# A change to a kernel

A Trainium2 kernel in raw Bass. Each change is traced through the code before it is run; then its result is given, and at the end why.

## The inputs

The reference program's inputs, by name, type and shape:

~~~text
L0_attn_x: float32 [2, 2048, 256]
L0_attn_Wq_w: float32 [256, 256]
L0_attn_Wq_b: float32 [256]
L0_attn_Wk_w: float32 [256, 256]
L0_attn_Wk_b: float32 [256]
L0_attn_Wv_w: float32 [256, 256]
L0_attn_Wv_b: float32 [256]
L0_attn_convq_w: float32 [256, 256, 3]
L0_attn_convq_b: float32 [256]
L0_attn_convk_w: float32 [256, 256, 3]
L0_attn_convk_b: float32 [256]
L0_attn_qproj_w: float32 [256, 512]
L0_attn_qproj_b: float32 [256]
L0_attn_kproj_w: float32 [256, 512]
L0_attn_kproj_b: float32 [256]
L0_attn_tau1_w: float32 [512, 1, 3]
L0_attn_tau1_b: float32 [512]
L0_attn_tau2_w: float32 [16, 512, 1]
L0_attn_tau2_b: float32 [16]
L0_attn_del1_w: float32 [512, 1, 3]
L0_attn_del1_b: float32 [512]
L0_attn_del2_w: float32 [16, 512, 1]
L0_attn_del2_b: float32 [16]
L0_attn_out_w: float32 [256, 256]
L0_attn_out_b: float32 [256]
L0_ffn_weight: float32 [256, 256]
L0_ffn_bias: float32 [256]
L0_ffn_delta_w: float32 [256, 8]
L0_ffn_delta_act: float32 [1]
~~~

## The kernel

This version passes the check below. Parts that the changes do not touch are left out, as marked.

~~~python
from contextlib import ExitStack
import concourse.bass as bass
from concourse import mybir
F32 = mybir.dt.float32
I32 = mybir.dt.int32
F32R = mybir.dt.float32r
BF16 = mybir.dt.bfloat16
ALU = mybir.AluOpType
ACT = mybir.ActivationFunctionType
AX = mybir.AxisListType
P = 128
NB, L, D = 2, 2048, 256
H, DK = 16, 16
CT = D // P
TAPS = 3
LP = L + TAPS - 1
CH = 512
NQ = L // CH
NCHUNK = NB * NQ
TT = CH // P
HG = 4
NG = NB * H // HG
NIT = NG * NQ
KT = L // P
HALF = P // 2
HH = HG // 2
K_PARTS = (0, 0, 1)
Q_PARTS = (0, 1, 0)
TERMS = len(K_PARTS)
# ... lines 30 to 35 left out
BLOCK = 32
NBLK = D // BLOCK
# ... lines 38 to 43 left out
def chain(eng, sem, base=0):
    count = [0]
    def link(instruction):
        count[0] += 1
        instruction.then_inc(sem, 1)
        eng.wait_ge(sem, base + count[0])
    link.count = count
# ... lines 51 to 55 left out
def quantise(nc, link, v, x, n, work, scratch, small, factor):
    p2, sc, rs = small
    blocks = lambda t: t.rearrange("p n (k e) -> p (n k) e", e=BLOCK)
    wide = lambda t: t.unsqueeze(2).broadcast_to([P, n * NBLK, BLOCK])
    link(nc.vector.tensor_reduce(p2, blocks(x), AX.X, ALU.max, apply_absolute_value=True))
# ... lines 61 to 74 left out
def layer_kernel(nc, t, out):
# ... lines 76 to 83 left out
    with ExitStack() as top:
        def sb(ctx, name, shape, dt=F32):
            return ctx.enter_context(nc.sbuf_tensor(name, shape, dt))
        def sem(name):
            return top.enter_context(nc.semaphore(name))
        ps = top.enter_context(nc.psum_tensor("ps", [P, 8, CH], F32))
# ... lines 90 to 92 left out
        ident_f = sb(top, "ident_f", [P, P])
        bv_bc = sb(top, "bv_bc", [P, D])
# ... lines 95 to 99 left out
        def group_load(eng, g, done, cols=slice(0, L)):
            b, h0 = g // (H // HG), g % (H // HG) * HG
            for n in range(GROUP_DMAS):
# ... lines 103 to 105 left out
                if r < 2 * TERMS:
                    dst, src, parts = (k_set, k_parts, K_PARTS) if r < TERMS else (q_set, q_parts, Q_PARTS)
                    r %= TERMS
                    eng.dma_start(dst[base + DK * r:base + DK * (r + 1), g % 2, :, cols].bitcast(F32),
                                  src[parts[r], b, heads, :, cols].rearrange("h d l -> d h l")).then_inc(done, 16)
                else:
                    eng.dma_start(k_set[base + ROW_AUG:base + ROW_AUG + 2, g % 2, :, cols].bitcast(F32),
                                  delta_parts[:, b, heads, cols]).then_inc(done, 16)
        loads_of = lambda groups: 16 * GROUP_DMAS * (NQ + groups - 1)
        UNITS = HH * TT * NQ
# ... lines 116 to 121 stand in the diff
                items.append((j, u))
                if u == DEFER - 1 and j > 0:
# ... lines 124 to 131 stand in the diff
        s_bank = lambda s: 4 + 2 * (s % 2)
        mx = sb(top, "mx", [P, 2, 2, HH, TT, NQ])
        s_full, s_free = sem("s_full"), sem("s_free")
# ... lines 135 to 137 left out
        def s_unit(pe, s):
            j, u = items[s]
            if s >= 2:
                pe.wait_ge(s_free, s - 1)
            g, lo = j // NQ, j % NQ * CH
            if u == 0 and j % NQ == 0:
                pe.wait_ge(group_loaded, loads_of(g + 1))
            qt, jh, kc = u // (HH * NQ), u // NQ % HH, u % NQ
            for half in range(2):
                r = rows_of(half, K_S)
                last = nc.tensor.matmul(ps[:, s_bank(s) + half, :], q_set[r, g % 2, jh, lo + qt * P:lo + (qt + 1) * P],
                                        k_set[r, g % 2, jh, kc * CH:(kc + 1) * CH], start=True, stop=True)
            last.then_inc(s_full, 1)
        def max_unit(dve, s):
            j, u = items[s]
            dve.wait_ge(s_full, s + 1)
            qt, jh, kc = u // (HH * NQ), u // NQ % HH, u % NQ
            b0 = s_bank(s)
            nc.vector.tensor_reduce(mx[:, j % 2, :, jh, qt, kc], ps[:, b0:b0 + 2, :], AX.X, ALU.max).then_inc(s_free, 1)
# ... lines 157 to 159 left out
        m_p = sb(early, "m_p", [P, 2, 2, CT, TAPS, D], F32R)
        wv_t = sb(early, "wv_t", [P, CT, D])
        wv_p = sb(early, "wv_p", [P, 2, CT, D], F32R)
# ... lines 163 to 221 left out
        with nc.Block() as block:
            @block.sync
            def _(sp):
                def store_parts(dst, src, n, o, done):
                    b, lo = n // NQ, n % NQ * CH
                    sp.dma_start(dst[:, b, 2 * HG * o:2 * HG * (o + 1), :, lo:lo + CH].rearrange("t h d l -> (h d) t l"),
                                 src[:, o].bitcast(F32)).then_inc(done, 16)
# ... lines 229 to 239 left out
                for n in range(NCHUNK):
# ... lines 241 to 250 left out
                    for o in range(CT):
                        src = tau_rows[b, 2 * HG * o:2 * HG * (o + 1), lo:lo + CH].unsqueeze(1).broadcast_to([2 * HG, DK, CH])
                        sp.dma_start(tau_r[:, o], src).then_inc(tau_loaded, 16)
# ... lines 254 to 266 left out
                sp.wait_ge(k_stored, 16 * CT * NCHUNK)
                sp.wait_ge(q_stored, 16 * CT * NCHUNK)
                sp.wait_ge(d_stored, 16 * NCHUNK)
                sp.wait_ge(group_loaded, loads_of(1))
            @block.gpsimd
            def _(pool):
                nc.gpsimd.memset(ident_f[:], 0.0).then_inc(ident_ready, 1)
# ... lines 274 to 283 left out
            def _(act):
# ... lines 285 to 326 left out
                for n in range(NCHUNK):
# ... lines 328 to 332 left out
                    nc.scalar.activation(td[32:32 + H, :], ps[32:32 + H, TD_BANK, :], ACT.Sigmoid, bias=pw_b[32:32 + H, :]).then_inc(td_ready, 1)
# ... lines 334 to 354 left out
            def _(dve):
# ... lines 356 to 371 left out
                def v_bias(n, v):
                    dve.wait_ge(v_full, 2 * n + v + 1)
                    if n == 0:
                        dve.wait_ge(ones_set, 3)
                    nc.vector.tensor_tensor(
                        v_all[:, n * TT + 2 * v:n * TT + 2 * v + 2, :, 0:DK], ps[:, V_BANK, :].rearrange("p (a h d) -> p a h d", a=2, h=H),
                        bv_bc[:].rearrange("p (h d) -> p h d", h=H).unsqueeze(1).broadcast_to([P, 2, H, DK]), ALU.add).then_inc(v_evac, 1)
# ... lines 379 to 390 left out
                def m_split(s, order):
                    for t_ in range(TAPS):
                        n = TAPS * order + t_
                        dve.wait_ge(m_full, n + 1)
                        src, parts = ps[:, 3 * order + t_, :].rearrange("p (c o) -> p c o", c=CT), [m_p[:, k, s, :, t_, :] for k in range(2)]
                        if s == 0:
                            high(nc.vector, parts[0], src).then_inc(m_out, 1)
                            dve.wait_ge(m_out, 2 * n + 1)
                            low(nc.vector, parts[1], src, parts[0]).then_inc(m_out, 1)
                        else:
                            nc.vector.tensor_scalar(parts[0], src, DK ** -0.5, None, ALU.mult).then_inc(m_out, 1)
                            dve.wait_ge(m_out, 2 * n + 1)
                            nc.vector.scalar_tensor_tensor(parts[1], src, DK ** -0.5, parts[0].bitcast(F32), ALU.mult, ALU.subtract).then_inc(m_out, 1)
                link = chain(dve, dve_chain)
                def side_bias_of(s, order):
# ... lines 406 to 414 left out
                    if s == 1:
                        last = nc.vector.tensor_scalar(bias, bias, DK ** -0.5, None, ALU.mult)
# ... lines 417 to 419 left out
                for order, s in enumerate((1, 0)):
                    for t_ in range(TAPS):
                        dve.wait_ge(d_full, TAPS * order + t_ + 1)
                        for c in range(CT):
                            src = ps[:, 3 * order + t_, D * c:D * (c + 1)]
                            if t_ == 1:
                                nc.vector.tensor_tensor(d_t[:, s, c, t_, :], src, proj[:, s, c, :], ALU.add).then_inc(d_out, 1)
                            else:
                                nc.vector.tensor_copy(d_t[:, s, c, t_, :], src).then_inc(d_out, 1)
# ... lines 429 to 440 left out
                    k_lows(0, o)
                def pre_max(n, place):
                    for s in pre_at.get((n, place), ()):
# ... lines 444 to 451 stand in the diff
                    if n > 0:
                        k_lows(n, 0)
                    if more:
                        tap(n + 1, 0, range(4, 8))
                    pre_max(n, 1)
                    if n > 0:
                        k_lows(n, 1)
# ... lines 459 to 464 stand in the diff
                        tap(n + 1, 2, range(4))
                    pre_max(n, 3)
                    v_bias(n, 1)
# ... lines 468 to 479 left out
            def _(pe):
                half = lambda n: ps[:, n // 2, (n % 2) * D:(n % 2 + 1) * D]
                for order, s in enumerate((1, 0)):
# ... lines 483 to 490 left out
                for order, s in enumerate((1, 0)):
# ... lines 492 to 508 left out
                def project(n, side, o, done):
                    terms = [(c, tap, k) for c in range(CT) for tap in range(TAPS) for k in THREE]
                    for m, (c, tap, (kw, kx_)) in enumerate(terms):
                        last = nc.tensor.matmul(ps[:, o, :], m_p[:, kw, side, c, tap, P * o:P * (o + 1)], x_p[:, n % 2, kx_, c, tap:tap + CH],
                                                start=(m == 0), stop=(m == len(terms) - 1))
                    last.then_inc(done, 1)
# ... lines 515 to 537 left out
                for n in range(NCHUNK):
# ... lines 539 to 553 left out
                    project(n, 0, 0, q_full)
# ... lines 555 to 560 left out
                    project(n, 0, 1, q_full)
                    pre_scores(n, 5)
                    if n + 1 < NCHUNK:
# ... lines 564 to 566 left out
        fw = sb(top, "fw", [P, CT, D])
        fw_p = sb(top, "fw_p", [P, 2, CT, D], F32R)
        wo_t = sb(top, "wo_t", [P, CT, D])
        ident_b = sb(top, "ident_b", [P, P], BF16)
        ones3 = sb(top, "ones3", [P, P], BF16)
        bias3 = sb(top, "bias3", [P, 2, 2, D], BF16)
        bias_in = sb(top, "bias_in", [P, 2, D])
        z = sb(top, "z", [P, NCHUNK, ZW])
        rz = sb(top, "rz", [P, NCHUNK, ZW])
        x_in = sb(top, "x_in", [P, 2, TT, D])
        v_first = v_all[:, 0:KT].rearrange("p k h w -> p (k h w)")
        a_t = [v_first[:, CT * CH * p:CT * CH * (p + 1)].rearrange("p (c q) -> p c q", c=CT) for p in range(2)]
# ... lines 579 to 592 stand in the diff
                sp.dma_start(z[:, n], z_rows[n].rearrange("g h (s e) -> (g h s) e", e=ZW)).then_inc(z_loaded[k], 16)
        def z_reciprocal(dve, k):
            lo, hi = Z_SETS[k]
            dve.wait_ge(z_loaded[k], 16 * (hi - lo))
            nc.vector.reciprocal(rz[:, lo:hi], z[:, lo:hi]).then_inc(z_ready, 1)
        def z_store(sp, k):
            sp.wait_ge(z_ready, k + 1)
            for n in range(*Z_SETS[k]):
                sp.dma_start(rz_rows[n].rearrange("g h (s e) -> (g h s) e", e=ZW), rz[:, n]).then_inc(z_stored[k], 16)
        def chunk_load(sp, n):
            p, k = n % 2, z_set_of(n)
            sp.dma_start(x_in[:, p], t["x"][n * CH:(n + 1) * CH, :].rearrange("(a p) d -> p a d", p=P)).then_inc(x_in_loaded[p], 16)
            for g in range(HG):
                i = n // NQ * (HG * NQ) + g * NQ + n % NQ
                half = slice(64 * (g % 2), 64 * (g % 2) + 64)
                src = att[i].rearrange("(h r) q -> h r q", h=HG)[:, 0:DK, :]
                sp.dma_start(a_t[p][half, g // 2, :], src).then_inc(a_loaded[p], 16)
            sp.wait_ge(z_stored[k], 16 * (Z_SETS[k][1] - Z_SETS[k][0]))
            for c in range(CT):
                src = rz_rows[n, 2 * c:2 * (c + 1)].rearrange("g h q -> (g h) q").unsqueeze(1).broadcast_to([2 * HG, DK, CH])
                sp.dma_start(r_t[p][:, c, :], src).then_inc(a_loaded[p], 16)
        with ExitStack() as s3:
            y = sb(s3, "y", [P, 2, TT, D])
            work = sb(s3, "work", [P, TT, D])
# ... lines 617 to 623 stand in the diff
            o_sb = sb(s3, "o_sb", [P, 2, TT, D])
            stats = sb(s3, "stats", [P, 2, 2, TT, 6])
            mv = sb(s3, "mv", [P, 2, 2, TT, 2])
            std = sb(s3, "std", [P, 2, 2, TT])
            rstd = sb(s3, "rstd", [P, 2, 2, TT])
            shift = sb(s3, "shift", [P, 2, 2, TT])
            small = [sb(s3, f"small{n}", [P, TT * NBLK]) for n in range(3)]
            fq_ready, chain_fw, fw_ready, chain_w = sem("fq_ready"), sem("chain_fw"), sem("fw_ready"), sem("chain_w")
            bias_cut, bias_ready, ident_cast = sem("bias_cut"), sem("bias_ready"), sem("ident_cast")
            o_full, t_full, f_full = sem("o_full"), sem("t_full"), sem("f_full")
            t_evac, xq_ready, y_ready, out_ready = sem("t_evac"), sem("xq_ready"), sem("y_ready"), sem("out_ready")
# ... lines 635 to 637 left out
            chain_norm = [sem(f"chain_norm{k}") for k in range(2)]
            chain_quant = sem("chain_quant")
            out_stored = [sem(f"out_stored{p}") for p in range(2)]
            tok = lambda bank0, a: ps[:, bank0 + a // 2, (a % 2) * D:(a % 2 + 1) * D]
            o_bank = lambda n: 4 + 2 * (n % 2) if n < EARLY else 4
            t_bank = lambda n: 6 + n % 2
            f_bank = lambda n: 2 * (n % 2)
# ... lines 645 to 651 left out
            cut_f = work[:, 0:2]
            ev = sb(s3, "ev", [P, CH])
            nm = sb(s3, "nm", [P, HG * TT])
            nm_pad = sb(s3, "nm_pad", [P, P], F32R)
            nm_parts = nm_pad[:, 0:2 * HG * TT].rearrange("p (h t q) -> p h t q", h=HG, t=2)
            nm_rows = sb(s3, "nm_rows", [2 * HG * TT, P], F32R)
# ... lines 658 to 663 left out
            att_stored = sem("att_stored")
            nm_max, nm_high = sem("nm_max"), sem("nm_high")
            pad_zero = sem("pad_zero")
            rows_set = sem("rows_set")
            ROWS_INC = 16 * HG
# ... lines 669 to 676 stand in the diff
            def rows_store(sp, j):
                sp.wait_ge(s_free, rows_at[j] + 1)
                g, lo = j // NQ, j % NQ * CH
                for h in range(HG):
                    row = HALF * (h // HH) + ROW_MAX
                    sp.dma_start(q_set[row:row + 2, g % 2, h % HH, lo:lo + CH].bitcast(F32).rearrange("t (a l) -> t a l", a=TT),
                                 nm_rows[h * 2 * TT:(h + 1) * 2 * TT, :].bitcast(F32)).then_inc(rows_set, 16)
# ... lines 684 to 691 stand in the diff
                            for c in range(CT):
                                for o in range(CT):
                                    last = nc.tensor.transpose(ps[:, s_bank(s), c * D + o * P:c * D + (o + 1) * P], w_quant[:, o, P * c:P * (c + 1)], ident_f[:])
                            last.then_inc(s_full, 1)
                            return
                        if u != "rows":
                            s_unit(pe, s)
                            return
                        pe.wait_ge(s_free, s - 1)
                        pe.wait_ge(nm_ready, j + 1)
                        nc.tensor.transpose(ps[:, s_bank(s), 0:P], nm_pad[:].bitcast(F32), ident_f[:]).then_inc(s_full, 1)
                    def st(x, jh):
                        i, kt = x // KT, x % KT
                        g, lo = i // NQ, i % NQ * CH
                        if kt == 0 and jh == 0:
                            pe.wait_ge(rows_set, ROWS_INC * (i + 1))
                        for half in range(2):
                            n = HG * x + HH * jh + half
# ... lines 710 to 712 left out
                            nc.tensor.matmul(ps[:, st_bank(n), :], k_set[r, g % 2, jh, kt * P:(kt + 1) * P],
                                             q_set[r, g % 2, jh, lo:lo + CH], start=True, stop=True).then_inc(st_full, 1)
                    def pv_half(i, kt, part):
                        x = KT * i + kt
                        if part == 0:
                            if kt == 0 and i > 0:
                                pe.wait_ge(att_evac, i)
                            if i % NQ == 0 and kt % 4 == 0:
                                pe.wait_ge(v_ready, 4 * (i // NQ) + kt // 4 + 1)
                            pe.wait_ge(e_ready, HG * (x + 1))
                        for h in range(HG):
                            last = nc.tensor.matmul(ps[32 * h:32 * (h + 1), 0, PVW * part:PVW * (part + 1)], v_grp[:, kt, h, :],
                                                    e[:, x % E_BUFS, h * CH + PVW * part:h * CH + PVW * (part + 1)],
                                                    start=(kt == 0 and part == 0), stop=(kt == KT - 1 and part == 1), skip_group_check=True)
# ... lines 727 to 748 stand in the diff
                        pe.wait_ge(xq_ready, n + 1)
                        if n >= 2:
                            pe.wait_ge(t_evac, 2 * n - 2)
                        else:
                            pe.wait_ge(y_ready, EARLY)
                        dst = ps[:, t_bank(n), :].bitcast(BF16)
                        for a in range(TT):
                            for c in range(CT):
                                col = (a * CT + c) * P
                                last = nc.tensor.transpose(dst[:, col:col + P], xq_of[n % 4][:, a, P * c:P * (c + 1)], ident_b[:])
                        last.then_inc(t_full, 1)
                    def linear(n):
                        if n == 0:
                            pe.wait_ge(att_evac, NIT)
                            pe.wait_ge(fw_ready, 1)
                            pe.wait_ge(e_ready, NIT * TILES)
                        if n >= 2:
                            pe.wait_ge(out_ready, n - 1)
# ... lines 767 to 773 stand in the diff
                            for c in range(CT):
                                for part in range(2):
                                    last = nc.tensor.matmul(tok(f_bank(n), a), xq_t[:, n % 2, a, c, :], fw_p[:, part, c, :], start=False,
                                                            stop=(c == CT - 1 and part == 1), skip_group_check=True)
                            if a % 2:
                                last.then_inc(f_full, 1)
                    for s in range(PRE, lead_in):
                        s_item(s)
                        for m in range(WARM):
                            for half in range(2):
                                r = rows_of(half, K_S)
                                nc.tensor.matmul(ps[:, st_bank(half), :], q_set[r, 0, 0, 0:P], k_set[r, 0, 0, 0:CH], start=True, stop=True)
                    for x in range(AHEAD):
                        for jh in range(HH):
# ... lines 788 to 795 stand in the diff
                            for jh in range(HH):
                                pv_half(i, k, jh)
                                if x + AHEAD < NIT * KT:
                                    st(x + AHEAD, jh)
# ... lines 800 to 815 stand in the diff
                        act.wait_ge(mean[k], n + 1)
                        nc.scalar.activation(std[:, k, n % 2], mv[:, k, n % 2, :, 1], ACT.Sqrt, bias=eps_col[:]).then_inc(root[k], 1)
                    def norm(k, n, bank0, dst, done):
# ... lines 819 to 826 stand in the diff
                    def finish(n):
                        if n >= 2:
                            act.wait_ge(out_stored[n % 2], 16 * (n // 2))
                        norm(1, n, f_bank(n), o_sb[:, n % 2], out_ready)
                    def turn(n):
                        for k in range(2):
                            act.wait_ge(t_full, n + 1)
                            if n >= 2:
                                act.wait_ge(f_full, 2 * n - 2)
                            nc.scalar.activation(xq_t[:, n % 2, 2 * k:2 * k + 2].rearrange("p a c q -> p (a c q)"),
                                                 ps[:, t_bank(n), :].bitcast(BF16)[:, 2 * k * D:2 * (k + 1) * D], ACT.Copy).then_inc(t_evac, 1)
                    def evacuate(i):
                        act.wait_ge(pv_done, KT * (i + 1))
                        if i > 0:
                            act.wait_ge(att_stored, 32 * i)
                        nc.scalar.activation(ev[:], ps[:, 0, :], ACT.Copy).then_inc(att_evac, 1)
                    for x in range(NIT * KT):
# ... lines 844 to 846 left out
                        for jh in range(HH):
                            for half in range(2):
                                n = HG * x + HH * jh + half
                                h = HH * half + jh
                                act.wait_ge(st_full, n + 1)
# ... lines 852 to 867 stand in the diff
                    nc.vector.memset(nm_pad[:].bitcast(F32), 0.0).then_inc(pad_zero, 1)
                    def run_items(first, last):
                        for s in range(first, last):
                            j, u = items[s]
                            if u == "ft":
                                dve.wait_ge(s_full, s + 1)
                                dve.wait_ge(fd_exp, 2)
                                link = chain(dve, chain_fw)
                                link(nc.vector.tensor_scalar(fw[:], ps[:, s_bank(s), :].rearrange("p (i o) -> p i o", i=CT), act_factor[:], 0.25, ALU.mult, ALU.mult))
                                nc.vector.engine_nop().then_inc(s_free, 1)
                                link(high(nc.vector, fw_p[:, 0], fw[:]))
                                low(nc.vector, fw_p[:, 1], fw[:], fw_p[:, 0]).then_inc(fw_ready, 1)
                                continue
                            if u == "rows":
                                dve.wait_ge(s_full, s + 1)
# ... lines 883 to 888 stand in the diff
                            if u == 0 and j >= 2:
                                dve.wait_ge(nm_max, j - 1)
                            max_unit(dve, s)
                            if u == UNITS - 1:
                                dve.wait_ge(s_free, s + 1)
                                if j > 0:
                                    dve.wait_ge(nm_ready, j)
                                nc.vector.tensor_reduce(nm[:], mx[:, j % 2].rearrange("p a j q c -> p (a j q) c"), AX.X, ALU.max, negate=True).then_inc(nm_max, 1)
                    W_STEP = 6
                    w_first = items.index(W_AT)
# ... lines 899 to 901 left out
                    dve.wait_ge(bias_ready, 1)
                    w_link = chain(dve, chain_w)
                    def link_and_run(instruction):
                        w_link(instruction)
                        run_items(cursor[0], cursor[0] + W_STEP)
                        cursor[0] += W_STEP
# ... lines 908 to 921 stand in the diff
                    def scale_shift(k, n):
# ... lines 923 to 929 stand in the diff
                    wide = lambda m: m.unsqueeze(2).broadcast_to([P, TT * NBLK, BLOCK])
# ... lines 931 to 942 stand in the diff
                        link(nc.vector.tensor_scalar(scr[:], scr[:], 1.0, 0.75 * 2.0**23, ALU.max, ALU.mult))
                    def rounds(n):
                        link(nc.vector.tensor_tensor(work[:], work[:], scr[:], ALU.add))
                        link(nc.vector.tensor_tensor(work[:], work[:], scr[:], ALU.subtract))
                        if n >= 4:
                            dve.wait_ge(t_full, n - 3)
                        nc.vector.tensor_tensor(blocks(xq_of[n % 4]), blocks(work[:]), wide(p2), ALU.mult).then_inc(xq_ready, 1)
                        dve.wait_ge(xq_ready, n + 1)
                    def normalised(n):
                        p = n % 2
                        dve.wait_ge(affine[0], n + 1)
# ... lines 954 to 976 stand in the diff
                            if n + 1 < EARLY:
# ... lines 978 to 989 stand in the diff
                    def refill(g, c):
                        b, h0 = g // (H // HG), g % (H // HG) * HG
                        nc.gpsimd.tensor_copy(v_grp[:, 4 * c:4 * (c + 1), :, 0:VW],
                                              v_all[:, b * KT + 4 * c:b * KT + 4 * (c + 1), h0:h0 + HG, :]).then_inc(v_ready, 1)
                    def split_max(j):
                        pool.wait_ge(nm_max, j + 1)
                        if j > 0:
                            pool.wait_ge(s_full, rows_at[j - 1] + 1)
# ... lines 998 to 1001 left out
                    def biases():
                        pool.wait_ge(ffn_loaded, 16 * 4)
                        link = chain(pool, bias_cut)
                        link(nc.gpsimd.memset(bias3[:], 0.0))
                        link(nc.gpsimd.memset(ones3[:], 0.0))
                        link(nc.gpsimd.tensor_copy(ident_b[:], ident_f[:]))
                        for k, row in enumerate((0, 32, 64)):
                            link(nc.gpsimd.memset(ones3[row:row + 1], 1.0))
                            for r in range(2):
                                link(nc.gpsimd.tensor_copy(bias3[row:row + 1, :, r], bias_in[row:row + 1]))
# ... lines 1012 to 1015 left out
                        pool.sem_inc(bias_ready, 1)
                    def normalise(n):
                        p = n % 2
                        pool.wait_ge(a_loaded[p], A_INC * (n // 2 + 1))
                        nc.gpsimd.tensor_tensor(a_t[p], a_t[p], r_t[p], ALU.mult).then_inc(a_norm, 1)
                    nc.gpsimd.memset(v_grp[:], 0.0).then_inc(v_zero, 1)
                    pool.wait_ge(v_zero, 1)
                    for c in range(4):
                        refill(0, c)
                    pool.wait_ge(pad_zero, 1)
                    split_max(0)
# ... lines 1027 to 1039 stand in the diff
                    def att_store(i):
                        sp.wait_ge(att_evac, i + 1)
                        sp.dma_start(att[i], ev[:]).then_inc(att_stored, 16)
                        n, g = i // (HG * NQ) * NQ + i % NQ, i // NQ % HG
                        sp.dma_start(z_rows[n, g], ev[DK:P:2 * DK, :]).then_inc(att_stored, 16)
                    def out_store(n):
# ... lines 1046 to 1052 stand in the diff
                    for k, name in enumerate(("bo", "bf")):
                        sp.dma_start(bias_in[:, k], t[name].partition_broadcast(P)).then_inc(ffn_loaded, 16)
                    rows_store(sp, 0)
                    for i in range(NIT):
                        g = i // NQ
                        if i % NQ == 0 and g < NG - 1:
# ... lines 1059 to 1062 left out
                        if i == Z_AT:
                            sp.wait_ge(att_stored, 32 * i)
                            z_load(sp, 0)
                        if i == Z_AT + 4:
                            z_store(sp, 0)
                        if i == Z_AT + 6:
# ... lines 1069 to 1090 stand in the diff
                        sp.wait_ge(out_stored[p], 16 * (NCHUNK // 2))
                    sp.wait_ge(rows_set, ROWS_INC * NIT)
                    sp.wait_ge(group_loaded, loads_of(NG))
def kernel(**inputs):
# ... lines 1095 to 1097 left out
    a = {k.removeprefix("L0_"): np.asarray(v) for k, v in inputs.items()}
# ... lines 1099 to 1101 left out
    arrays = {"x": x.reshape(NB * L, D), "x_t": x_t}
# ... lines 1103 to 1108 left out
    for k in ("tau", "del"):
        arrays[f"{k}1w"] = a[f"attn_{k}1_w"].reshape(D, 2, TAPS)
        arrays[f"{k}1b"] = a[f"attn_{k}1_b"].reshape(D, 2)
# ... lines 1112 to 1115 left out
    arrays = {f"in_{k}": np.ascontiguousarray(v) for k, v in arrays.items()}
    nc = bacc.Bacc("TRN2", target_bir_lowering=False, num_devices=1)
    t = {k[3:]: nc.dram_tensor(k, v.shape, mybir.dt.from_np(v.dtype), kind="ExternalInput").ap() for k, v in arrays.items()}
    out = nc.dram_tensor("out", (NB * L, D), F32, kind="ExternalOutput").ap()
# ... lines 1120 to 1122 left out
~~~

## The check

Each version is built for the chip and then run in the instruction-level simulator with its race detector on. The run must end, and the outputs must be finite and agree with the reference within bounds. A version can fail by a data race, a semaphore race, a deadlock, NaN or inf, wrong values, a read of memory that it has not written, or a refusal by the build. The simulator fills memory that was never written with NaN and refuses most reads of bytes that still belong to an earlier tile. The race detector takes semaphore waits and drains, with what follows from them, as order. Queue order serves between TensorE's matmuls and transposes, except in the row-tile case below; on another engine it does not order a compute instruction's write after an earlier compute instruction's read, whatever the distance. It also counts as data races, when nothing orders them, two engines on one PSUM bank and 32-partition quadrant, reads included; two matmuls from different row tiles of one tiling mode into one bank and quadrant; and two Pool instructions in which different Q7 cores both read or both write the same 16 partitions, the cores being counted from each operand's start partition. A wait on an engine's compute instruction covers its earlier compute instructions. Most reads of SBUF or PSUM bytes last written under another tensor's name are refused, padding included.

## Change 1, to the kernel above

~~~diff
--- before.py
+++ after.py
@@ -116,6 +116,7 @@
         LEAD = 12
         DEFER = 3
         W_AT, FT_AT = (22, 0), (25, UNITS // 2)
+        O_AT = {(27 + n, 8 * a + 5): ("o", n, a) for n in range(2) for a in range(TT)}
         items = []
         for j in range(NIT):
             for u in range(UNITS):
@@ -124,8 +125,11 @@
                     items.append((j - 1, "rows"))
                 if (j, u) == FT_AT:
                     items.append((j, "ft"))
+                if (j, u) in O_AT:
+                    items.append((j, O_AT[j, u]))
         items.append((NIT - 1, "rows"))
         rows_at = {j: s for s, (j, u) in enumerate(items) if u == "rows"}
+        o_at = {u[1:]: s for s, (j, u) in enumerate(items) if (j, u) in [(k[0], v) for k, v in O_AT.items()]}
         lead_in = items.index((1, LEAD))
         PER = UNITS + 1
         SLOTS = 2 * KT
@@ -444,8 +448,6 @@
                         max_unit(dve, s)
                 for n in range(NCHUNK):
                     more = n + 1 < NCHUNK
-                    if n == 0:
-                        v_bias(n, 0)
                     if more:
                         tap(n + 1, 0, range(4))
                     pre_max(n, 0)
@@ -459,6 +461,7 @@
                         v_bias(n, 0)
                     else:
                         side_bias_of(0, 1)
+                        v_bias(n, 0)
                     pre_max(n, 2)
                     if more:
                         split_low(n + 1)
@@ -579,14 +582,14 @@
         r_t = [v_first[:, CT * CH * (2 + p):CT * CH * (3 + p)].rearrange("p (c q) -> p c q", c=CT) for p in range(2)]
         v_second = v_all[:, KT:NB * KT].rearrange("p k h w -> p (k h w)")
         CD = TT * D
-        z_loaded = [sem(f"z_loaded{k}") for k in range(3)]
-        z_stored = [sem(f"z_stored{k}") for k in range(3)]
+        z_loaded = [sem(f"z_loaded{k}") for k in range(4)]
+        z_stored = [sem(f"z_stored{k}") for k in range(4)]
         z_ready = sem("z_ready")
         a_loaded = [sem(f"a_loaded{p}") for p in range(2)]
         x_in_loaded = [sem(f"x_in_loaded{p}") for p in range(2)]
         a_norm = sem("a_norm")
         A_INC = 16 * (HG + CT)
-        Z_SETS = ((0, NQ), (NQ, NCHUNK - 1), (NCHUNK - 1, NCHUNK))
+        Z_SETS = ((0, NQ), (NQ, NQ + 2), (NQ + 2, NQ + 3), (NQ + 3, NCHUNK))
         z_set_of = lambda n: next(k for k, (lo, hi) in enumerate(Z_SETS) if lo <= n < hi)
         def z_load(sp, k):
             for n in range(*Z_SETS[k]):
@@ -617,7 +620,7 @@
             scr = sb(s3, "scr", [P, TT, D])
             xq = sb(s3, "xq", [P, 2, TT, D], BF16)
             tiles = lambda flat: flat.rearrange("p (a d) -> p a d", a=TT)
-            y_of = [y[:, 0], y[:, 1]] + [tiles(v_second[:, CD * p:CD * (p + 1)]) for p in range(2)]
+            y_of = [y[:, 0], y[:, 1]] + [tiles(v_second[:, CD * p:CD * (p + 1)]) for p in (0, 1, 3)]
             xq_of = [xq[:, 0], xq[:, 1]] + [tiles(v_second[:, 2 * CD + CD // 2 * p:2 * CD + CD // 2 * (p + 1)].bitcast(BF16)) for p in range(2)]
             EARLY = 4
             xq_t = sb(s3, "xq_t", [P, 2, TT, CT, P], F32R)
@@ -669,8 +672,8 @@
             TILES = KT * HG
             Z_AT = NIT // NB
             LAST = (NIT - 1) * KT
-            PROJECT_AT = [LAST - 3, LAST - 3, LAST - 2, LAST - 2] + [LAST - 1 + m for m in range(3 * TT)]
-            ROOT_AT = {LAST + 1: 0, LAST + 5: 1, LAST + 10: 2}
+            PROJECT_AT = {x0 + a: (n, a) for n, x0 in ((2, LAST - 2), (3, LAST + 2), (4, LAST + 11)) for a in range(TT)}
+            ROOT_AT = {LAST - 1: (0, 1), LAST + 5: (2,), LAST + 9: (3,)}
             PVW = CH // 2
             WARM = 3
             st_bank = lambda n: 1 + n % ST_BUFS
@@ -684,8 +687,26 @@
             with nc.Block() as block:
                 @block.tensor
                 def _(pe):
+                    def block_of(dst, p, a):
+                        nc.tensor.matmul(dst, ones3[:], bias3[:, 0, 0, :], start=True, stop=False)
+                        nc.tensor.matmul(dst, ident_f[:], x_in[:, p, a, :], start=False, stop=False)
+                        for c in range(CT):
+                            last = nc.tensor.matmul(dst, a_t[p][:, c, P * a:P * (a + 1)], wo_t[:, c, :], start=False, stop=(c == CT - 1))
+                        return last
+                    def loaded(n):
+                        pe.wait_ge(x_in_loaded[n % 2], 16 * (n // 2 + 1))
+                        pe.wait_ge(a_norm, n + 1)
                     def s_item(s):
                         j, u = items[s]
+                        if isinstance(u, tuple):
+                            n, a = u[1:]
+                            pe.wait_ge(s_free, s - 1)
+                            if a == 0:
+                                loaded(n)
+                            if (n, a) == (0, 0):
+                                pe.wait_ge(bias_ready, 1)
+                            block_of(ps[:, s_bank(s), 0:D], n % 2, a).then_inc(s_full, 1)
+                            return
                         if u == "ft":
                             pe.wait_ge(s_free, s - 1)
                             pe.wait_ge(fq_ready, 1)
@@ -727,22 +748,13 @@
                         if part == 1:
                             last.then_inc(pv_done, 1)
                     def project(n, a):
-                        p = n % 2
                         if a == 0:
-                            pe.wait_ge(x_in_loaded[p], 16 * (n // 2 + 1))
-                            pe.wait_ge(a_norm, n + 1)
-                            if n == 0:
-                                pe.wait_ge(bias_ready, 1)
+                            loaded(n)
+                            if n < EARLY:
                                 pe.wait_ge(s_free, len(items))
-                            if 2 <= n <= EARLY:
-                                pe.wait_ge(y_ready, n - 1)
-                            if n > EARLY:
-                                pe.wait_ge(y_ready, n)
-                        dst = tok(o_bank(n), a)
-                        nc.tensor.matmul(dst, ones3[:], bias3[:, 0, 0, :], start=True, stop=False)
-                        nc.tensor.matmul(dst, ident_f[:], x_in[:, p, a, :], start=False, stop=False)
-                        for c in range(CT):
-                            last = nc.tensor.matmul(dst, a_t[p][:, c, P * a:P * (a + 1)], wo_t[:, c, :], start=False, stop=(c == CT - 1))
+                            else:
+                                pe.wait_ge(y_ready, 3 if n == EARLY else n)
+                        last = block_of(tok(o_bank(n), a), n % 2, a)
                         if a % 2:
                             last.then_inc(o_full, 1)
                     def transposed(n):
@@ -767,7 +779,7 @@
                         for k in range(2):
                             nc.tensor.matmul(ps[:, f_bank(n) + k, :], ones3[:], bias3[:, 1].rearrange("p r d -> p (r d)"), start=True, stop=False, skip_group_check=True)
                             for a in (2 * k, 2 * k + 1):
-                                nc.tensor.matmul(tok(f_bank(n), a), ident_f[:], y_of[n % 4][:, a, :], start=False, stop=False, skip_group_check=True)
+                                nc.tensor.matmul(tok(f_bank(n), a), ident_f[:], y_of[n % 5][:, a, :], start=False, stop=False, skip_group_check=True)
                         for a in range(TT):
                             if a % 2 == 0:
                                 pe.wait_ge(t_evac, 2 * n + a // 2 + 1)
@@ -788,8 +800,9 @@
                             st(x, jh)
                     issued = lead_in
                     for i in range(NIT):
-                        due = min(PER, len(items) - issued)
-                        slots = SLOTS if due == PER else SLOTS * 3 // 4
+                        goal = items.index((i + 2, LEAD)) if i + 2 < NIT else len(items) - 1
+                        due = goal - issued
+                        slots = SLOTS * 3 // 4 if i == NIT - 2 else SLOTS
                         first = issued
                         for k in range(KT):
                             x = KT * i + k
@@ -800,16 +813,16 @@
                                 while issued < first + min(due, due * (2 * k + jh + 1) // slots):
                                     s_item(issued)
                                     issued += 1
-                            for n in range(EARLY):
-                                for a in range(TT):
-                                    if x == PROJECT_AT[n * TT + a]:
-                                        project(n, a)
+                                if i == NIT - 2 and 2 * k + jh == slots:
+                                    s_item(len(items) - 1)
+                            if x in PROJECT_AT:
+                                project(*PROJECT_AT[x])
                     for n in range(NCHUNK):
                         transposed(n)
-                        if n + EARLY < NCHUNK:
+                        linear(n)
+                        if n + EARLY + 1 < NCHUNK:
                             for a in range(TT):
-                                project(n + EARLY, a)
-                        linear(n)
+                                project(n + EARLY + 1, a)
                 @block.scalar
                 def _(act):
                     def root_of(k, n):
@@ -819,8 +832,8 @@
                         p = n % 2
                         root_of(k, n)
                         act.wait_ge(affine[k], n + 1)
-                        if k == 0:
-                            act.wait_ge(f_full, 2 * n - 6)
+                        if k == 0 and n >= 5:
+                            act.wait_ge(f_full, 2 * n - 8)
                         for a in range(TT):
                             last = nc.scalar.activation(dst[:, a], tok(bank0, a), ACT.Identity, scale=rstd[:, k, p, a:a + 1], bias=shift[:, k, p, a:a + 1])
                         last.then_inc(done, 1)
@@ -852,16 +865,15 @@
                                 nc.scalar.activation(e[:, x % E_BUFS, h * CH:(h + 1) * CH], ps[:, st_bank(n), :], ACT.Exp).then_inc(e_ready, 1)
                             if i > 0 and kt == AHEAD - 1 and jh == 0:
                                 evacuate(i - 1)
-                        if x in ROOT_AT:
-                            root_of(0, ROOT_AT[x])
-                    root_of(0, 3)
+                        for n in ROOT_AT.get(x, ()):
+                            root_of(0, n)
                     evacuate(NIT - 1)
                     for n in range(NCHUNK):
                         turn(n)
                         if n >= 1:
                             finish(n - 1)
                         if n + EARLY < NCHUNK:
-                            norm(0, n + EARLY, o_bank(n + EARLY), y_of[n % 4], y_ready)
+                            norm(0, n + EARLY, o_bank(n + EARLY), y_of[(n + EARLY) % 5], y_ready)
                     finish(NCHUNK - 1)
                 @block.vector
                 def _(dve):
@@ -883,6 +895,11 @@
                                 if j > 0:
                                     dve.wait_ge(rows_set, j * ROWS_INC)
                                 nc.vector.tensor_copy(nm_rows[:], ps[0:2 * HG * TT, s_bank(s), 0:P]).then_inc(s_free, 1)
+                                continue
+                            if isinstance(u, tuple):
+                                n, a = u[1:]
+                                dve.wait_ge(s_full, s + 1)
+                                nc.vector.tensor_copy(y_of[n][:, a], ps[:, s_bank(s), 0:D]).then_inc(s_free, 1)
                                 continue
                             if (j, u) == (Z_AT + 3, 0):
                                 z_reciprocal(dve, 0)
@@ -908,14 +925,25 @@
                     quantise(nc, link_and_run, w_quant, fw[:], CT, work[:, 0:CT], scr[:, 0:CT], [m[:, 0:CT * NBLK] for m in small],
                              fd[:].rearrange("p a k -> p (a k)")).then_inc(fq_ready, 1)
                     run_items(cursor[0], len(items))
-                    def moments(k, n, full, bank0):
+                    moments_at = lambda k, n: 2 if (k, n) == (0, 1) else 2 * n + 1
+                    shift_at = lambda k, n: 3 if (k, n) == (0, 0) else 2 * n + 2
+                    def moments(k, n):
                         p = n % 2
                         for a in range(TT):
-                            if a % 2 == 0:
-                                dve.wait_ge(full, 2 * n + a // 2 + 1)
-                            last = nc.vector.bn_stats(stats[:, k, p, a], tok(bank0, a))
+                            if k == 1:
+                                if a % 2 == 0:
+                                    dve.wait_ge(f_full, 2 * n + a // 2 + 1)
+                                src = tok(f_bank(n), a)
+                            elif n < 2:
+                                dve.wait_ge(s_free, o_at[n, a] + 1)
+                                src = y_of[n][:, a]
+                            else:
+                                if a % 2 == 0:
+                                    dve.wait_ge(o_full, 2 * (n - 2) + a // 2 + 1)
+                                src = tok(o_bank(n), a)
+                            last = nc.vector.bn_stats(stats[:, k, p, a], src)
                         last.then_inc(chain_norm[k], 1)
-                        dve.wait_ge(chain_norm[k], 2 * n + 1)
+                        dve.wait_ge(chain_norm[k], moments_at(k, n))
                         for a in range(TT):
                             last = nc.vector.bn_aggr(mv[:, k, p, a], stats[:, k, p, a])
                         last.then_inc(mean[k], 1)
@@ -923,7 +951,7 @@
                         p = n % 2
                         dve.wait_ge(root[k], n + 1)
                         nc.vector.reciprocal(rstd[:, k, p], std[:, k, p]).then_inc(chain_norm[k], 1)
-                        dve.wait_ge(chain_norm[k], 2 * n + 2)
+                        dve.wait_ge(chain_norm[k], shift_at(k, n))
                         nc.vector.scalar_tensor_tensor(shift[:, k, p], mv[:, k, p, :, 0], -1.0, rstd[:, k, p], ALU.mult, ALU.mult).then_inc(affine[k], 1)
                     p2, sc, rs = (m[:] for m in small)
                     blocks = lambda m: m.rearrange("p n (k e) -> p (n k) e", e=BLOCK)
@@ -931,12 +959,12 @@
                     link = chain(dve, chain_quant)
                     def scales(n):
                         dve.wait_ge(y_ready, n + 1)
-                        link(nc.vector.tensor_reduce(p2, blocks(y_of[n % 4]), AX.X, ALU.max, apply_absolute_value=True))
+                        link(nc.vector.tensor_reduce(p2, blocks(y_of[n % 5]), AX.X, ALU.max, apply_absolute_value=True))
                         link(nc.vector.tensor_scalar(p2, p2, TINY, None, ALU.max))
                         link(nc.vector.tensor_scalar(p2.bitcast(I32), p2.bitcast(I32), EXPONENT, None, ALU.bitwise_and))
                         link(nc.vector.tensor_scalar(sc, p2, 0.25, act_factor[:], ALU.mult, ALU.mult))
                         link(nc.vector.reciprocal(rs, sc))
-                        link(nc.vector.tensor_tensor(blocks(work[:]), blocks(y_of[n % 4]), wide(rs), ALU.mult))
+                        link(nc.vector.tensor_tensor(blocks(work[:]), blocks(y_of[n % 5]), wide(rs), ALU.mult))
                     def steps(n):
                         link(nc.vector.tensor_scalar(work[:], work[:], 6.0, -6.0, ALU.min, ALU.max))
                         link(nc.vector.tensor_scalar(scr[:].bitcast(I32), work[:].bitcast(I32), EXPONENT, None, ALU.bitwise_and))
@@ -954,23 +982,30 @@
                         if n == 2:
                             dve.wait_ge(v_ready, 4 * NG)
                         for a in range(TT):
-                            last = nc.vector.tensor_scalar(y_of[n][:, a], tok(o_bank(n), a), rstd[:, 0, p, a:a + 1], shift[:, 0, p, a:a + 1], ALU.mult, ALU.add)
+                            src = y_of[n][:, a] if n < 2 else tok(o_bank(n), a)
+                            last = nc.vector.tensor_scalar(y_of[n][:, a], src, rstd[:, 0, p, a:a + 1], shift[:, 0, p, a:a + 1], ALU.mult, ALU.add)
                         last.then_inc(y_ready, 1)
-                    moments(0, 0, o_full, o_bank(0))
+                    z_reciprocal(dve, 1)
+                    moments(0, 0)
+                    moments(0, 1)
                     scale_shift(0, 0)
                     normalised(0)
                     for n in range(NCHUNK):
                         m = n - EARLY
                         if m >= 0:
-                            moments(1, m, f_full, f_bank(m))
+                            moments(1, m)
                         scales(n)
                         if m >= 0:
                             scale_shift(1, m)
                         steps(n)
-                        if n + 1 < NCHUNK:
-                            moments(0, n + 1, o_full, o_bank(n + 1))
-                        else:
-                            moments(1, EARLY, f_full, f_bank(EARLY))
+                        if 2 <= n + 1 < NCHUNK:
+                            moments(0, n + 1)
+                        if n + 1 == NCHUNK:
+                            moments(1, EARLY)
+                        if n == 1:
+                            z_reciprocal(dve, 2)
+                        if n == EARLY:
+                            z_reciprocal(dve, 3)
                         rounds(n)
                         if n + 1 < NCHUNK:
                             scale_shift(0, n + 1)
@@ -978,12 +1013,8 @@
                                 normalised(n + 1)
                         else:
                             scale_shift(1, EARLY)
-                        if n == 1:
-                            z_reciprocal(dve, 1)
-                        if n == EARLY:
-                            z_reciprocal(dve, 2)
                     for n in range(EARLY + 1, NCHUNK):
-                        moments(1, n, f_full, f_bank(n))
+                        moments(1, n)
                         scale_shift(1, n)
                 @block.gpsimd
                 def _(pool):
@@ -1027,13 +1058,16 @@
                     biases()
                     for i in range(NIT):
                         g = i // NQ
+                        if i in (Z_AT + 8, Z_AT + 14):
+                            normalise(2 * (i == Z_AT + 14))
+                            normalise(2 * (i == Z_AT + 14) + 1)
                         for c in range(4):
                             if c == 2 and i + 1 < NIT:
                                 split_max(i + 1)
                             if i % NQ == NQ - 1 and i + 1 < NIT:
                                 pool.wait_ge(pv_done, KT * i + 4 * (c + 1))
                                 refill(g + 1, c)
-                    for n in range(NCHUNK):
+                    for n in range(EARLY, NCHUNK):
                         normalise(n)
                 @block.sync
                 def _(sp):
@@ -1046,7 +1080,10 @@
                         sp.wait_ge(out_ready, n + 1)
                         sp.dma_start(out[n * CH:(n + 1) * CH, :].rearrange("(a p) d -> p a d", p=P), o_sb[:, n % 2]).then_inc(out_stored[n % 2], 16)
                     def next_load(n):
-                        sp.wait_ge(o_full, 2 * n - 2)
+                        if n < EARLY:
+                            sp.wait_ge(s_free, o_at[n - 2, TT - 1] + 1)
+                        else:
+                            sp.wait_ge(o_full, 2 * n - 6)
                         chunk_load(sp, n)
                     sp.dma_start(fw[:], t["ffn_w"].rearrange("(a p) i -> p a i", p=P)).then_inc(ffn_loaded, 16)
                     sp.dma_start(wo_t[:], t["wo"].rearrange("(a p) o -> p a o", p=P)).then_inc(ffn_loaded, 16)
@@ -1069,22 +1106,27 @@
                             sp.wait_ge(v_ready, 4 * NG // NB)
                             for n in range(2):
                                 chunk_load(sp, n)
+                        if i == NIT - 2:
+                            sp.wait_ge(att_stored, 32 * i)
+                            z_load(sp, 1)
                         if i + 1 < NIT:
                             rows_store(sp, i + 1)
+                        if i == NIT - 3:
+                            next_load(2)
+                            next_load(3)
                     sp.wait_ge(att_stored, 32 * (NIT - 1))
-                    z_load(sp, 1)
-                    next_load(2)
-                    next_load(3)
+                    z_load(sp, 2)
                     z_store(sp, 1)
                     next_load(4)
                     next_load(5)
+                    z_store(sp, 2)
                     att_store(NIT - 1)
+                    next_load(6)
                     sp.wait_ge(att_stored, 32 * NIT)
-                    z_load(sp, 2)
-                    z_store(sp, 2)
-                    next_load(6)
+                    z_load(sp, 3)
+                    z_store(sp, 3)
+                    next_load(7)
                     out_store(0)
-                    next_load(7)
                     for n in range(1, NCHUNK):
                         out_store(n)
                     for p in range(2):
~~~

### Trace

1. Hunks in order.
 - O_AT puts eight tuples ("o", n, a) into `items`; `o_at` maps them to item numbers.
 - `v_bias(0, 0)` moves behind `side_bias_of(0, 1)`.
 - Z_SETS becomes (0,4),(4,6),(6,7),(7,8), with two more semaphores.
 - `y_of` gains a fifth slot at `v_second[3*CD:4*CD]`.
 - PROJECT_AT and ROOT_AT are retimed.
 - PE gets `block_of`, `loaded` and an "o" branch. `project` loses chunks 0 and 1, and its waits change. `linear` uses `n % 5`. The issue loop uses `goal`. The tail runs `linear` before `project(n + 5)`.
 - ACT: `f_full` wait 2n-8 from n=5; roots 0 and 1 together.
 - DVE: "o" copies, new `moments` counts, in-place `normalised`, moved `z_reciprocal`.
 - Pool: `normalise` 0 to 3 move inside the loop.
 - SP: `next_load` and the z work are reordered.

2. Item numbers. NIT=32, UNITS=32, KT=16, LAST=496. The keys are (27|28, 5/13/21/29), all below 32, so all eight are appended. `u[1:]` is evaluated only for tuples that matched. Each item gives one `s_full` and one `s_free`: in the "o" branch, `block_of(...).then_inc(s_full, 1)` and `tensor_copy(...).then_inc(s_free, 1)`, so later thresholds still count items.

3. Issue loop. At i=0 issue starts at (1,12), goal (2,12), due 33. At i=26 due is 37: three "o" items come before rows 27, which is item 27 of the batch; 37*24//32=27, so it goes at slot 23, k=11. At i=30 goal is len-1, due 20, slots 24; slot 23 finishes the 20 and slot 24 issues the last rows item. At i=31 `issued` equals goal, so due is 0 and nothing repeats. Does `st` of iteration 31 precede that last item? It starts at k=16-AHEAD. AHEAD's value is left out; only AHEAD of 4 or more would reach k=12 first. Steady iterations issue rows at slot 23, one slot earlier. No printed line shows a failure.

4. First "o" item, issued at i=25. PE waits `s_free, s - 1`, so the bank pair's former reader is done. It waits x_in_loaded, a_norm 1 and bias_ready. Who gives a_norm? Pool at i=24, `normalise(0)`, waits a_loaded from SP's chunk_load at i=22. Pool reaches i=24 after pv_done of iteration 23, which PE has passed. `biases()` waits `ffn_loaded, 16 * 4`, which covers wo_t. The output is bank 4 or 6, columns 0:256, with `start=True` on the first matmul.

5. Does Pool at i=30 stall a cycle? `normalise(2)` needs chunk_load(2), issued by SP at i=29 after rows_store(30). Its waits are `s_free` past o_at[0,3] (j=27, issued at i=26) and z_stored[0]. Rows 30 is item (31,2)'s neighbour, issued at i=29, fed by split_max(30) at Pool i=29. After normalise(3), split_max(31) runs, then rows 31 at PE slot 24. No arrow returns. Overwriting x_in[0], a_t[0] and r_t[0] is safe: the DVE copy follows s_full, which follows PE's reads, which follow Pool's a_norm.

6. SP at i=30 waits att_stored 960 and loads z for chunks 4 and 5, whose tiles are 16,20,24,28 and 17,21,25,29, all at most 29. The line issuing att_store in the loop is left out; the same form `32 * i` stands at Z_AT. rows_store(31) follows and depends on nothing later.

7. DVE counts. chain_norm[0]: moments(0,0) makes 1, moments(0,1) makes 2, scale_shift(0,0) makes 3, scale_shift(0,1) at the end of n=0 makes 4, moments(0,2) makes 5 and `2*n+1` is 5. For k=1 the order stays 1,2,3,4. The parity slots: mv[0,0] is rewritten by moments(0,2) after `normalised(0)` waited affine[0] 1, which covers shift(0,0)'s read. rstd[0,0] is rewritten after scales waited y_ready.

8. In-place chunks 0 and 1: bn_stats reads y after the `s_free, o_at[n, a] + 1` wait, which covers the copy. `normalised` writes after the chain_norm wait, so write after read is ordered by a semaphore. The operands are fp32 SBUF with [P,1] scalars, legal on VectorE.

9. Roots inside the exp loop. ACT at x=495 needs mean 2. DVE needs all items and z_loaded[1]; neither needs ACT past 495. At 501 mean 3 needs o_full 2, from project(2) at 494 to 497. z_reciprocal(2) needs att_stored 992, that is evacuate(30), near the start of iteration 31. At 505 mean 4 needs project(3), 498 to 501, and root 3 from 501.

10. project(4) at 507 waits a_norm 5 and y_ready 3. SP's next_load(4) waits o_full 2 and z_stored[1]; z_store(1) has z_ready 2. y_ready 3 means normalised(2) left banks 4 and 5. SP reaches att_store(31) only after next_load(5) and z_store(2), so PE is fed before ACT must end.

11. Tail. PE: transposed(0), linear(0), project(5) with y_ready 5, given by ACT's norm(0,4) after turn(0). norm(0,4) needs affine 5 from DVE n=3, with o_full 6 already reached. DVE n=4: moments(1,0) needs linear(0); scale_shift(1,0) needs finish(0), after turn(1), after transposed(1), after project(5): all reachable. moments(0,5) waits o_full 8, which project(5) gives. z_reciprocal(3) needs SP past next_load(6), o_full 6. project(6) waits y_ready 6, from norm(0,5), DVE n=4. project(7) waits y_ready 7 and chunk_load(7), after z_store(3). linear(2) waits out_ready 1 from finish(0). The last trips only drain.

12. Is y_of free when reused? Chunk 4 takes slot 4, columns 3072:4096; xq_of holds 2048:3072, so they are disjoint. Pool's last refill read of v_all is covered by `dve.wait_ge(v_ready, 4 * NG)`, then affine. Chunk 5 takes slot 0: f_full 2 proves linear(0) done; chunk 6 has 4, chunk 7 has 6. The readers scales and linear and the writer norm agree on n % 5. Every write is under v_all or y.

13. Is y free at item (27,5)? Aliases in the omitted lines could use it before; w_quant's last printed reader is the "ft" transpose at (25,16), finished before by s_full.

14. z and a_loaded semaphores: next_load(4..7) wait o_full 2, 4, 6, 8, so each parity has one chunk in flight. z_loaded[1] expects 32 from two DMAs, the others 64, 16 and 16. z_ready is one engine's count, in set order 0,1,2,3.

15. The moved `v_bias(0,0)` now follows tap(1,...), the same position as for n>0. Could PE block on v_evac before something side_bias_of(0,1) awaits? PE's chunk lines and the body of side_bias_of are left out; the printed d_full work precedes the chunk loop. It stays open, with no failure shown.

16. Weighing. No printed line gives a race or a cycle. The riskiest new access is ACT writing chunks 4 to 7 into five rotating y slots, closed by `act.wait_ge(f_full, 2 * n - 8)` and, for slot 4, by v_ready through affine. If it fails, a deadlock around the omitted AHEAD or v_bias lines is likeliest. The forecast is a pass.

Verdict before the run: it passes the check (chance of passing: 77 in 100).

### Result

The version passed the check. It also gave the right result on a Trainium2 chip.

## Why change 1 passed

A near version deadlocked:

~~~text
DeadlockException: Deadlock detected!
simulate(): machine quiescent with 56 timeline(s) still parked — deadlock:
  core 0 I-14323: parked on SemWait { wait: SyncWait { sync_type: semaphore, id: 190, ant_name: Some("e_ready"), wait_mode: sem_ge_imm, wait_value: Some(2005), wait_reg: None }, receive_overhead_ns: 29 }
  core 0 I-19485: parked on SemWait { wait: SyncWait { sync_type: semaphore, id: 178, ant_name: Some("mean0"), wait_mode: sem_ge_imm, wait_value: Some(3), wait_reg: None }, receive_overhead_ns: 8 }
[cut]
~~~

From that version to this one:

~~~diff
--- before.py
+++ after.py
@@ -674,5 +674,5 @@
             LAST = (NIT - 1) * KT
             PROJECT_AT = {x0 + a: (n, a) for n, x0 in ((2, LAST - 2), (3, LAST + 2), (4, LAST + 11)) for a in range(TT)}
-            ROOT_AT = {LAST - 1: (0, 1), LAST + 4: (2,), LAST + 8: (3,)}
+            ROOT_AT = {LAST - 1: (0, 1), LAST + 5: (2,), LAST + 9: (3,)}
             PVW = CH // 2
             WARM = 3
@@ -926,6 +926,6 @@
                              fd[:].rearrange("p a k -> p (a k)")).then_inc(fq_ready, 1)
                     run_items(cursor[0], len(items))
-                    moments_at = lambda k, n: 2 * n + 1 if k == 1 else max(1, 2 * n)
-                    shift_at = lambda k, n: 2 * n + 2 if k == 1 else min(2 * n + 3, 2 * NCHUNK)
+                    moments_at = lambda k, n: 2 if (k, n) == (0, 1) else 2 * n + 1
+                    shift_at = lambda k, n: 3 if (k, n) == (0, 0) else 2 * n + 2
                     def moments(k, n):
                         p = n % 2
~~~

The easiest place to break is DVE's count on `chain_norm[0]`. The new order calls `moments(0, 0)` and `moments(0, 1)` before `scale_shift(0, 0)`, so the increments run 1, 2, 3. At n=0 the reciprocal in `scale_shift(0, 1)` makes 4, and at n=1 `moments(0, 2)` makes 5. The version waits for exactly these: `2 if (k, n) == (0, 1) else 2 * n + 1` and `3 if (k, n) == (0, 0) else 2 * n + 2`.

The near version's `min(2 * n + 3, 2 * NCHUNK)` asks for 5 at (0, 1), where only 4 increments exist; the fifth stands behind that wait on the same engine. DVE then never runs `moments(0, 2)`, and `mean[0]` stays at 2.

The message fits: `mean0` is awaited at 3. In that version `LAST + 4` places the wait after x=500, when ACT has given 4*501 = 2004 `e_ready` increments, so another instruction stays parked at 2005. DVE's own wait is in the cut part, but the printed order gives it: the third increment of `mean[0]` comes only from `moments(0, 2)`, which stands behind the wait for 5. Whether `LAST + 4` alone would hang depends on `AHEAD` and the left-out lines of `st`; not run separately.

The deciding rule comes from the code: a wait must not exceed the increments that can precede it.

The trace in hindsight. The forecast was right. Step 7 decided it: it counts 1, 2, 3, 4, 5 on `chain_norm[0]` and sets the last against its wait; the near version stops one wait earlier, in `scale_shift(0, 1)`. Steps 9 to 12 follow the roots, projections and y slots without a cycle.

Step 9 does not test PE's run-ahead in `st` against the roots at 501 and 505. Steps 3, 6, 13 and 15 rest partly on left-out lines: `AHEAD`, the `att_store` call, aliases of `y`, and PE's `v_evac` waits. The pass settles these doubts for the simulator, and the chip run gave the right result.

To carry over. When normalisation stages are reordered around one shared chain semaphore, recount its increments in the new program order and compare every wait formula with that count, above all for the first indices that break the pattern.
